# A change to a kernel

A Trainium2 kernel in raw Bass. Each change is traced through the code before it is run; then its result is given, and at the end why.

## The inputs

From the reference program:

~~~python
kernel_name = 'mk_cond_seq_d2_seqx_r8_71e28d'
~~~

The reference program's inputs, by name, type and shape:

~~~text
x: float32 [4, 256, 256]
cond_2048: float32 [4, 256]
mask_1x1xSxS_ff0: float32 [1, 1, 256, 256]
L0_cond_W_ada: float32 [512, 256]
L0_cond_b_ada: float32 [512]
L0_cond_Wq: float32 [256, 256]
L0_cond_Wkd: float32 [64, 256]
L0_cond_Wku: float32 [64, 64]
L0_cond_Wvu: float32 [64, 64]
L0_cond_Wo: float32 [256, 256]
L1_cond_Wqkv: float32 [768, 256]
L1_cond_q_bias: float32 [256]
L1_cond_v_bias: float32 [256]
L1_cond_scale_mul_log: float32 [1, 16, 1, 1]
L1_cond_Wproj: float32 [256, 256]
L1_cond_bproj: float32 [256]
L1_cond_Wada: float32 [1536, 256]
L1_cond_bada: float32 [1536]
L1_cond_Wfc1: float32 [1024, 256]
L1_cond_bfc1: float32 [1024]
L1_cond_Wfc2: float32 [256, 1024]
L1_cond_bfc2: float32 [256]
~~~

## The kernel

This version passes the check below. Parts that the changes do not touch are left out, as marked.

~~~python
import concourse.bass as bass
from concourse import mybir
from contextlib import ExitStack
B, T, C = 4, 256, 256
P = 128
NT, NC = T // P, C // P
H, D, HKV = 16, 16, 4
GROUP = 4
NG = H // GROUP
HID = 4 * C
NF = HID // P
SLOT = 64
STACK = 3 * D
KVW = HKV * D
QK0 = C + KVW
W0 = C + 2 * KVW
NEG = -1e30
LOWEST = -3e38
LN0_EPS, LN1_EPS = 1e-5, 1e-6
ADA0, ADA1 = 4, 8
NADA = ADA0 + ADA1
SB = 0
TB, NTB = 2, 3
OB = 5
MB = 6
PB = TB + 1
XB = 7
S_USES = (3, 4)
S_ALL = (S_USES[0] * NG, S_USES[1] * NG)
FILL_BLOCKS = (((0, 1), (2, 3), (8,), (4, 5), (6, 7), (12,)),
               ((0, 1), (8, 9), (2, 3), (10, 11), (4, 5), (12, 13), (6, 7), (14, 15)))
FILLS = (len(FILL_BLOCKS[0]), len(FILL_BLOCKS[1]))
FIRST_FILLS, FILLS_AHEAD = (3, 2), 5
FILL_BANK = (XB, SB + 1, XB, XB, XB, OB, XB, OB)
LAST_IN_PB = max(n for n in range(H) if TB + n % NTB == PB)
QKV_USES = (2, 3)
GB = (2, 3, 4, 6)
SEQ_P, SEQ_S = (11, 21, 1), 2
def build(nc, x, condT, w_adaT, w_ada1T, b_adaT, b_gamma, wqT, wkd, wkuvT, woT, wqkvT, q_bias, v_bias,
          scale_log, wprojT, bproj, wfc1T, bfc1T, wfc2T, bfc2, bias_q, bias_k, ident_d, rope_d, hide_q_d,
          hide_k_d, sel_d, out):
    f32, f32r, bf16 = mybir.dt.float32, mybir.dt.float32r, mybir.dt.bfloat16
    ALU, ACT, AX = mybir.AluOpType, mybir.ActivationFunctionType, mybir.AxisListType
    ctx = ExitStack()
    with ctx:
        def sb(name, shape, dt=f32):
            return ctx.enter_context(nc.sbuf_tensor(name, shape, dt))
        def sem(name):
            return ctx.enter_context(nc.semaphore(name))
        condT_sb = sb("condT_sb", [P, NC, B])
        w_ada_sb = sb("w_ada_sb", [P, NC, 2 * C])
        w_ada1_sb = sb("w_ada1_sb", [P, NC, 6 * C])
        b_ada_sb = sb("b_ada_sb", [P, NADA])
        b_gamma_sb = sb("b_gamma_sb", [B, 2 * C])
        w0_sb = sb("w0_sb", [P, NC, W0])
# ... lines 56 to 74 left out
        sel = sb("sel", [2 * GROUP, GROUP, P], f32r)
        bias_f = sb("bias_f", [P, 2, NT, T])
        bias_hi = sb("bias_hi", [P, 2, NT, T], f32r)
        bias_lo = sb("bias_lo", [P, 2, NT, T], f32r)
        biased_f = sb("biased_f", [P, 2, NT, T])
        biased_rows = sb("biased_rows", [P, 1])
        ones = sb("ones", [P, 1])
        biased_flag = sb("biased_flag", [1, 1], mybir.dt.int32)
        silu_e = sb("silu_e", [P, NC, B])
        silu_d = sb("silu_d", [P, NC, B])
        silu_r = sb("silu_r", [P, NC, B])
        siluT = sb("siluT", [P, NC, B])
        adaT = sb("adaT", [P, NADA, B])
        gamma_rows = sb("gamma_rows", [B, 2 * C])
        gamma = sb("gamma", [P, B, 2, C])
        gamma_dram = nc.dram_tensor("gamma_dram", [B, 2 * C], f32, kind="Internal").ap()
# ... lines 91 to 93 left out
        bg = sb("bg", [P, B, 2, C])
        ada_now = sb("ada_now", [P, NADA])
        stats = sb("stats", [P, NT, 6])
        mv = sb("mv", [P, NT, 2])
# ... lines 98 to 125 left out
        ps = ctx.enter_context(nc.psum_tensor("ps", [P, 8, 512], f32))
        cond_in, ada0_in, ident_in, w0_in = sem("cond_in"), sem("ada0_in"), sem("ident_in"), sem("w0_in")
        rope_in, ada1_in, hide_in, scale_in = sem("rope_in"), sem("ada1_in"), sem("hide_in"), sem("scale_in")
        mask_in, late_in = sem("mask_in"), sem("late_in")
        silu_exp, silu_ready, sm_ready, sm_min = sem("silu_exp"), sem("silu_ready"), sem("sm_ready"), sem("sm_min")
        dve_setup, setup_mm, pads_set = sem("dve_setup"), sem("setup_mm"), sem("pads_set")
        ada0_ready, w0_ready, consts_ready, ada1_ready = sem("ada0_ready"), sem("w0_ready"), sem("consts_ready"), sem("ada1_ready")
        rows_ready, gamma_stored, gamma_in, mask_ready = sem("rows_ready"), sem("gamma_stored"), sem("gamma_in"), sem("mask_ready")
        rows_counted, count_done, flag_ready = sem("rows_counted"), sem("count_done"), sem("flag_ready")
        x_first, x_rest = sem("x_first"), sem("x_rest")
        def per_layer(name, n=2):
            return [sem(f"{name}{L}") for L in range(n)]
# ... lines 138 to 143 left out
        stack_ready = per_layer("stack_ready")
        fill_done, fill_ready = per_layer("fill_done"), per_layer("fill_ready")
        max_cut, den_ready = per_layer("max_cut"), per_layer("den_ready")
        s_done, max_done, m_ready = per_layer("s_done"), per_layer("max_done"), per_layer("m_ready")
# ... lines 148 to 154 left out
        y_ready, y_stored = sem("y_ready"), sem("y_stored")
        ADA0_IN, W0_IN, ADA1_IN, HIDE_IN, MASK_IN, LATE_IN = 2 * 16, 3 * 16, 2 * 16, 3 * 16, 2 * 16, 11 * 16
        block = ctx.enter_context(nc.Block())
        x_v = x.rearrange("b (t p) c -> b p t c", p=P)
        out_v = out.rearrange("b (t p) c -> b p t c", p=P)
        def wide(w):
            return w.rearrange("(k p) n -> p k n", p=P)
        def rows(v):
            return v.partition_broadcast(P)
        @block.sync
        def _(sp):
            sp.dma_start(xs[:, 0], x_v[0]).then_inc(x_first, 16)
            sp.dma_start(w_ada_sb[:], wide(w_adaT)).then_inc(ada0_in, 16)
            sp.dma_start(w0_sb[:, :, 0:C], wide(wqT)).then_inc(w0_in, 16)
            sp.dma_start(rope[:], rope_d.rearrange("(t p) a d -> p t a d", p=P)).then_inc(rope_in, 16)
            sp.dma_start(w_ada1_sb[:], wide(w_ada1T)).then_inc(ada1_in, 16)
            sp.dma_start(b_gamma_sb[:], b_gamma.partition_broadcast(B)).then_inc(ada1_in, 16)
            sp.dma_start(hide_f[:, 0, :], hide_q_d).then_inc(hide_in, 16)
            sp.dma_start(hide_f[:, 1, :], hide_k_d).then_inc(hide_in, 16)
            sp.dma_start(sel_f[:], sel_d).then_inc(hide_in, 16)
            sp.dma_start(xs[:, 1:B].rearrange("p b t c -> p (b t) c"),
                         x[1:B].rearrange("b (t p) c -> p (b t) c", p=P)).then_inc(x_rest, 16)
            sp.dma_start(bias_f[:, 0], bias_q.rearrange("(t p) k -> p t k", p=P)).then_inc(mask_in, 16)
            sp.dma_start(bias_f[:, 1], bias_k.rearrange("(t p) k -> p t k", p=P)).then_inc(mask_in, 16)
            sp.dma_start(wo_sb[:], wide(woT)).then_inc(late_in, 16)
            sp.dma_start(wqkv_sb[:, 0, :], wqkvT[0:P, :]).then_inc(late_in, 16)
            sp.dma_start(wqkv_sb[:, 1, :], wqkvT[P:C, :]).then_inc(late_in, 16)
            sp.wait_ge(rows_ready, 1)
            sp.dma_start(gamma_dram, gamma_rows[:]).then_inc(gamma_stored, 16)
            sp.wait_ge(gamma_stored, 16)
            sp.dma_start(gamma[:].rearrange("p b a c -> p (b a c)"),
                         rows(gamma_dram.rearrange("b c -> (b c)"))).then_inc(gamma_in, 16)
            sp.dma_start(qv_bias_sb[:, 0], rows(q_bias)).then_inc(late_in, 16)
            sp.dma_start(qv_bias_sb[:, 1], rows(v_bias)).then_inc(late_in, 16)
            sp.dma_start(out_bias_sb[:, 0], rows(bproj)).then_inc(late_in, 16)
            sp.dma_start(out_bias_sb[:, 1], rows(bfc2)).then_inc(late_in, 16)
            sp.dma_start(wproj_sb[:], wide(wprojT)).then_inc(late_in, 16)
            sp.dma_start(bfc1_sb[:], bfc1T).then_inc(late_in, 16)
            sp.dma_start(wfc1_sb[:], wide(wfc1T)).then_inc(late_in, 16)
            sp.dma_start(wfc2_sb[:], wide(wfc2T)).then_inc(late_in, 16)
            with sp.Fori(0, B) as i:
                sp.wait_ge(y_ready, i * NT + NT)
                sp.dma_start(out_v[i], xs[:, i]).then_inc(y_stored, 16)
            sp.wait_ge(y_stored, B * 16)
        @block.gpsimd
        def _(pool):
# ... lines 201 to 205 left out
            def make_rstd(u, L):
                pool.wait_ge(var_ready[L], u + 1)
                pool.tensor_tensor(rstd[:, u], var_eps[:, u], minus_half[:], ALU.pow).then_inc(rstd_ready[L], 1)
            def prepare(u, L, before=None):
# ... lines 210 to 220 left out
                if L < 2:
# ... lines 222 to 229 left out
                    pool.wait_ge(raw_ready[L], (u + 1) * QKV_USES[L])
                    if before is not None:
                        pool.wait_ge(av_done[before[0]], (before[1] + 1) * NG)
                    if L == 0:
# ... lines 234 to 241 left out
            for b in range(1, B):
                make_rstd(b, 0)
            pool.wait_ge(late_in, LATE_IN)
            pool.wait_ge(gamma_in, 16)
            for b in range(B):
                pool.tensor_tensor(bg[:, b], out_bias_sb[:], gamma[:, b], ALU.mult).then_inc(bg_ready, 1)
            prepare(1, 0, (0, 0))
            with pool.Fori(1, B - 1) as i:
                prepare(i + 1, 0, (0, i))
                make_rstd(i - 1, 1)
# ... lines 252 to 255 left out
            make_rstd(B - 1, 1)
            with pool.Fori(1, B - 1) as i:
                prepare(i + 1, 1, (1, i))
                make_rstd(i - 1, 2)
            prepare(0, 2)
            make_rstd(B - 2, 2)
            make_rstd(B - 1, 2)
            with pool.Fori(0, B - 1) as i:
                prepare(i + 1, 2)
        @block.scalar
        def _(act):
# ... lines 267 to 276 left out
            def modulate(u, L):
                act.wait_ge(xnT_done[L], u + 1)
                at_scale = (0, ADA0, ADA0 + 2)[L]
                at_shift = (2, ADA0 + 4, ADA0 + 6)[L]
                for c in range(NC):
                    nc.scalar.activation(hT[:, c, :], ps[:, XB, c * T:(c + 1) * T], ACT.Identity,
                                         bias=ada_now[:, at_shift + c:at_shift + c + 1],
                                         scale=ada_now[:, at_scale + c:at_scale + c + 1]).then_inc(hT_ready[L], 1)
# ... lines 285 to 299 left out
            def take_fill(u, L, n):
                blocks = FILL_BLOCKS[L][n]
                act.wait_ge(fill_done[L], u * FILLS[L] + n + 1)
                nc.scalar.activation(qkT[:, blocks[0]:blocks[0] + len(blocks), :].rearrange("p j t -> p (j t)"),
                                     ps[:, FILL_BANK[n], 0:len(blocks) * T], ACT.Copy).then_inc(fill_ready[L], 1)
            def prepare(u, L):
                modulate(u, L)
                for n in range(QKV_USES[L]):
                    take_qkv(u, L, n)
                for n in range(FILLS_AHEAD):
                    take_fill(u, L, n)
            def take_projected(i, L):
                act.wait_ge(oc_done[L], i + 1)
                nc.scalar.activation(oT[:].rearrange("p c t -> p (c t)"), ps[:, MB, :],
                                     ACT.Copy).then_inc(oc_ready[L], 1)
            def take_outputs(i, L, g):
                act.wait_ge(av_done[L], i * NG + g + 1)
                nc.scalar.activation(oT_raw[:, g % 2, :], ps[:, OB, 0:T], ACT.Copy).then_inc(oT_evac[L], 1)
            def attention(i, L, before, u, LN):
                cols = 3 * P if L == 0 else 2 * T
                width = 3 * P if L == 0 else T
                for g in range(NG):
                    act.wait_ge(mT_done[L], i * NG + g + 1)
                    nc.scalar.activation(mT[:, g % 2, 0:width], ps[0:2 * GROUP, MB, 0:width],
                                         ACT.Copy).then_inc(mT_ready[L], 1)
                    if g == 1 and LN < 2:
                        take_qkv(u, LN, 1)
                    if g == 3 and LN == 1:
                        take_qkv(u, LN, 2)
                    for j in range(GROUP):
                        n = GROUP * g + j
                        act.wait_ge(st_done[L], i * H + n + 1)
                        nc.scalar.activation(prob[:, g % 2, j, 0:cols], ps[:, TB + n % NTB, 0:cols], ACT.Exp,
                                             scale=D ** -0.5 if L == 0 else 1.0).then_inc(exp_done[L], 1)
                        if (g, j) == (0, 0):
                            take_fill(i, L, 5)
                        if (g, j) == (0, 1):
                            modulate(u, LN)
                        if L == 1 and (g, j) in ((1, 1), (1, 2)):
                            take_fill(i, L, 5 + j)
                        if LN == 0 and g == 3 and j >= 1:
                            take_fill(u, LN, j - 1)
                    if g == 0 and before is not None:
                        take_projected(before[1], before[0])
                    if g == 0 and LN < 2:
                        take_qkv(u, LN, 0)
                    if g in (1, 2):
                        take_outputs(i, L, g - 1)
                if LN < 2:
                    for n in range(3 * (1 - LN), FIRST_FILLS[LN]):
                        take_fill(u, LN, n)
                take_outputs(i, L, NG - 2)
                if LN < 2:
                    take_fill(u, LN, FIRST_FILLS[LN])
                    take_fill(u, LN, FIRST_FILLS[LN] + 1)
                take_outputs(i, L, NG - 1)
                if LN < 2:
                    for n in range(FIRST_FILLS[LN] + 2, FILLS_AHEAD):
                        take_fill(u, LN, n)
            def mlp(i, last):
                for f in range(NF):
                    act.wait_ge(fc1_done, i * NF + f + 1)
                    nc.scalar.activation(gT[:, f, :], ps[:, GB[f % len(GB)], 0:T], ACT.Gelu_apprx_tanh,
                                         bias=bfc1_sb[:, f:f + 1]).then_inc(gelu_done, 1)
                if not last:
                    modulate(i + 1, 2)
            prepare(0, 0)
            attention(0, 0, None, 1, 0)
            with act.Fori(1, B - 1) as i:
                attention(i, 0, (0, i - 1), i + 1, 0)
            attention(B - 1, 0, (0, B - 2), 0, 1)
            attention(0, 1, (0, B - 1), 1, 1)
            with act.Fori(1, B - 1) as i:
                attention(i, 1, (1, i - 1), i + 1, 1)
            attention(B - 1, 1, (1, B - 2), 0, 2)
            take_projected(B - 1, 1)
            act.wait_ge(late_in, LATE_IN)
            with act.Fori(0, B - 1) as i:
                mlp(i, False)
            mlp(B - 1, True)
        @block.vector
        def _(dve):
            def chain(sem, u, per):
                n = [0]
                def step(ins):
                    n[0] += 1
                    ins.then_inc(sem, 1)
                    dve.wait_ge(sem, u * per + n[0])
                def finish():
                    assert n[0] == per, (sem, n[0], per)
                return step, finish
            setup = [0]
            def done(ins):
                setup[0] += 1
                ins.then_inc(dve_setup, 1)
                dve.wait_ge(dve_setup, setup[0])
# ... lines 396 to 399 left out
            done(nc.vector.reciprocal(silu_r[:], silu_d[:]))
            nc.vector.tensor_tensor(siluT[:], condT_sb[:], silu_r[:], ALU.mult).then_inc(silu_ready, 1)
            dve.wait_ge(scale_in, 16)
            nc.vector.tensor_scalar(sm_l[:], scale_sb[:], 4.605170185988092, None, ALU.min).then_inc(sm_min, 1)
            def take_ada(first, scales, end, bank, ready):
                part = adaT[:, first:end, :]
                done(nc.vector.tensor_tensor(part, ps[:, bank, first * B:end * B].rearrange("p (a b) -> p a b", b=B),
                                             b_ada_sb[:, first:end].unsqueeze(2).to_broadcast([P, end - first, B]),
                                             ALU.add))
                nc.vector.tensor_scalar(adaT[:, first:scales, :], adaT[:, first:scales, :],
                                        1.0, None, ALU.add).then_inc(ready, 1)
                dve.wait_ge(ready, 1)
            def take_w0():
                dve.wait_ge(setup_mm, 2)
                nc.vector.tensor_copy(w0_sb[:, :, C:W0], ps[:, 1, 0:NC * 2 * KVW].rearrange("p (k n) -> p k n", k=NC))\
                    .then_inc(w0_ready, 1)
            def constants():
                dve.wait_ge(ident_in, 16)
                dve.wait_ge(hide_in, HIDE_IN)
                nc.vector.tensor_copy(ident_b[:], ident[:]).then_inc(consts_ready, 1)
                nc.vector.tensor_copy(hide_q[:], hide_f[:, 0, :]).then_inc(consts_ready, 1)
                nc.vector.tensor_copy(hide_k[:], hide_f[:, 1, :]).then_inc(consts_ready, 1)
                nc.vector.tensor_copy(sel[:], sel_f[:]).then_inc(consts_ready, 1)
            def take_ada1():
                dve.wait_ge(ada1_in, ADA1_IN)
                dve.wait_ge(setup_mm, 3)
                nc.vector.tensor_tensor(gamma_rows[:], ps[0:B, 3, :], b_gamma_sb[:], ALU.add).then_inc(rows_ready, 1)
                take_ada(ADA0, ADA0 + 4, NADA, 2, ada1_ready)
            def mask_parts():
                nc.vector.tensor_copy(ident_r[:], ident[:])
                dve.wait_ge(mask_in, MASK_IN)
                done(nc.vector.tensor_scalar(bias_f[:], bias_f[:], LOWEST, None, ALU.max))
                done(nc.vector.tensor_copy(bias_hi[:], bias_f[:]))
                nc.vector.tensor_tensor(bias_lo[:], bias_f[:], bias_hi[:].bitcast(f32), ALU.subtract).then_inc(mask_ready, 1)
            def mask_count():
                done(nc.vector.tensor_scalar(biased_f[:], bias_f[:], 0.0, None, ALU.not_equal))
                nc.vector.tensor_reduce(biased_rows[:], biased_f[:].rearrange("p a t k -> p (a t k)"), AX.X,
                                        ALU.add).then_inc(rows_counted, 1)
            def norm_stats(u, L):
                step, finish = chain(stats_seq[L], u, SEQ_S)
                if L > 0:
                    dve.wait_ge(x_ready[L - 1], u * NT + NT)
                nc.vector.memset(wait_here[:], 0.0)
                for t in range(NT):
                    last = nc.vector.bn_stats(stats[:, t, :], xs[:, u, t, :])
                step(last)
                nc.vector.memset(wait_here[:], 0.0)
                for t in range(NT):
                    last = nc.vector.bn_aggr(mv[:, t, :], stats[:, t, :])
                step(last)
                nc.vector.tensor_copy(mean[:, u], mv[:, :, 0])
                nc.vector.tensor_scalar(var_eps[:, u], mv[:, :, 1], LN0_EPS if L == 0 else LN1_EPS, None,
                                        ALU.add).then_inc(var_ready[L], 1)
                finish()
            def norm_apply(u, L, step):
                if L == 2 and not isinstance(u, int):
                    dve.wait_ge(hT_ready[2], u * NC)
                step(nc.vector.tensor_copy(ada_now[:], adaT[:, :, u]))
                dve.wait_ge(rstd_ready[L], u + 1)
                for t in range(NT):
                    nc.vector.tensor_scalar(xn[:, t, :], xs[:, u, t, :], mean[:, u, t:t + 1], rstd[:, u, t:t + 1],
                                            ALU.subtract, ALU.mult).then_inc(xn_ready[L], 1)
            def put_stack(step, source, dst, hi2, lo_at=None):
                hi = dst(0)
                step(nc.vector.tensor_copy(hi.bitcast(f32r), source))
                last = nc.vector.tensor_copy(dst(hi2), hi)
                if lo_at is not None:
                    last = nc.vector.tensor_tensor(dst(lo_at), source, hi, ALU.subtract)
                return last
            def slots(t, first, count):
                return lambda at: stack[:, t, first:first + count, at * D:(at + 1) * D]
            def rope_stack(u, t, step):
                nh = H + HKV
                dve.wait_ge(raw_ready[0], u * QKV_USES[0] + t + 1)
                xv = qk[:, t, 0:QK0].rearrange("p (h d) -> p h d", d=D)
                av = qk_a[:, t, 0:QK0].rearrange("p (h d) -> p h d", d=D)
                bv = qk_b[:, t, 0:QK0].rearrange("p (h d) -> p h d", d=D)
                cos = rope[:, t, 0, :].unsqueeze(1).to_broadcast([P, nh, D])
                nc.vector.tensor_tensor(av, xv, cos, ALU.mult)
                for lo, hi in ((0, D // 2), (D // 2, 0)):
                    sin = rope[:, t, 1, lo:lo + D // 2].unsqueeze(1).to_broadcast([P, nh, D // 2])
                    last = nc.vector.tensor_tensor(bv[:, :, lo:lo + D // 2], xv[:, :, hi:hi + D // 2], sin, ALU.mult)
                step(last)
                step(nc.vector.tensor_tensor(av, av, bv, ALU.add))
                for a in range(2):
                    src_q = qk_a[:, t, 0:C].rearrange("p (g a r d) -> p g a r d", a=2, r=4, d=D)[:, :, a]
                    dst_q = stack[:, t, 0:H, :].rearrange("p (g r a) s -> p g r a s", a=2, r=4)[:, :, :, a, :]
                    put_stack(step, src_q, lambda at: dst_q[:, :, :, at * D:(at + 1) * D], 2, 1)
                src_k = qk_a[:, t, C:QK0].rearrange("p (b a d) -> p b a d", a=2, d=D)
                dst_k = stack[:, t, H:2 * H, :].rearrange("p (b r) s -> p b r s", r=H // 2)[:, :, 0:2, :]
                put_stack(step, src_k, lambda at: dst_k[:, :, :, at * D:(at + 1) * D], 1, 2).then_inc(stack_ready[0], 1)
            def head_squares(u, t, step):
                dve.wait_ge(squares_ready, u * NT + t + 1)
                step(nc.vector.tensor_reduce(ss[:, t, :], qk_a[:, t, :].rearrange("p (h d) -> p h d", d=D),
                                             AX.X, ALU.add))
# ... lines 495 to 505 left out
            def norm_stack(t, step):
                step(nc.vector.tensor_tensor(
                    qk_b[:, t, :].rearrange("p (h d) -> p h d", d=D), qk[:, t, :].rearrange("p (h d) -> p h d", d=D),
                    rs[:, t, :].unsqueeze(2).to_broadcast([P, 2 * H, D]), ALU.mult))
                src_q = qk_b[:, t, 0:C].rearrange("p (h d) -> p h d", d=D)
                src_k = qk_b[:, t, C:2 * C].rearrange("p (h d) -> p h d", d=D)
                put_stack(step, src_q, slots(t, 0, H), 2).then_inc(stack_ready[1], 1)
                put_stack(step, src_k, slots(t, H, H), 1).then_inc(stack_ready[1], 1)
            def maxima(i, L, g, uses):
                for n in uses:
                    s = S_USES[L] * g + n
                    dve.wait_ge(s_done[L], i * S_ALL[L] + s + 1)
                    heads, t, nh = score_use(L, g, n)
                    nc.vector.tensor_reduce(negmax[:, heads:heads + nh, t],
                                            ps[:, SB + s % 2, :].rearrange("p (h k) -> p h k", h=nh),
                                            AX.X, ALU.max, negate=True).then_inc(max_done[L], 1)
            def cut_maxima(i, L, g):
                dve.wait_ge(max_done[L], i * S_ALL[L] + S_USES[L] * (g + 1))
                nm = negmax[:, GROUP * g:GROUP * (g + 1), :].rearrange("p h t -> p t h")
                nc.vector.tensor_copy(m_parts[:, g, :, :, 0].bitcast(f32r), nm).then_inc(max_cut[L], 1)
                dve.wait_ge(max_cut[L], i * NG + g + 1)
                nc.vector.tensor_tensor(m_parts[:, g, :, :, 1], nm, m_parts[:, g, :, :, 0],
                                        ALU.subtract).then_inc(m_ready[L], 1)
            def divide(i, L, g):
                dve.wait_ge(otr_done[L], i * NG + g + 1)
                ov = ps[:, MB, 0:2 * P].rearrange("p (t h s) -> p t h s", t=NT, h=GROUP)
                nc.vector.reciprocal(den[:], ov[:, :, :, D]).then_inc(den_ready[L], 1)
                dve.wait_ge(den_ready[L], i * NG + g + 1)
                for t in range(NT):
                    og = o[:, t, g * GROUP * D:(g + 1) * GROUP * D]
                    ogv, ovv = og.rearrange("p (h d) -> p h d", d=D), ov[:, t, :, 0:D]
                    dv = den[:, t, :].unsqueeze(2).to_broadcast([P, GROUP, D])
                    if L == 1:
                        ogv = og.rearrange("p (b a d) -> p a b d", a=2, d=D)
                        ovv = ovv.rearrange("p (a b) d -> p a b d", a=2)
                        dv = den[:, t, :].rearrange("p (a b) -> p a b", a=2).unsqueeze(3).to_broadcast([P, 2, 2, D])
                    last = nc.vector.tensor_tensor(ogv, ovv, dv, ALU.mult)
                last.then_inc(o_ready[L], 1)
# ... lines 544 to 550 left out
                                            ALU.mult).then_inc(scaled_ready[1], 1)
                    dve.wait_ge(scaled_ready[1], i + 1)
                    new = scaled[:]
                for t in range(NT):
                    nc.vector.tensor_tensor(xs[:, i, t, :], xs[:, i, t, :], new[:, t, :],
                                            ALU.add).then_inc(x_ready[L], 1)
            def prepare(u, L):
                norm_stats(u, L)
                dve.wait_ge(ada0_in, ADA0_IN)
                dve.wait_ge(setup_mm, 1)
                take_ada(0, 2, ADA0, 0, ada0_ready)
                take_w0()
                step, finish = chain(pre_seq[L], u, SEQ_P[L])
                norm_apply(u, L, step)
                dve.wait_ge(rope_in, 16)
                dve.wait_ge(pads_set, 4)
                for t in range(NT):
                    rope_stack(u, t, step)
                finish()
                constants()
                take_ada1()
                dve.wait_ge(sm_ready, 1)
            def attention(i, L, before, u, LN):
                pre, pre_finish = chain(pre_seq[LN], u, SEQ_P[LN])
                uses = S_USES[L]
                maxima(i, L, 1, range(0, 2))
                norm_apply(u, LN, pre)
                if before is not None:
                    divide(before[1], before[0], NG - 1)
                maxima(i, L, 1, range(2, uses))
                cut_maxima(i, L, 1)
                if before is None:
                    norm_stats(2, 0)
                maxima(i, L, 2, range(uses))
                cut_maxima(i, L, 2)
                if before is None:
                    norm_stats(3, 0)
                if LN == 0:
                    dve.wait_ge(fill_done[L], (i + 1) * FILLS[L])
                    rope_stack(u, 0, pre)
                if LN == 1:
                    head_squares(u, 0, pre)
                if LN == 1:
                    head_squares(u, 1, pre)
                maxima(i, L, 3, range(uses))
                cut_maxima(i, L, 3)
                divide(i, L, 0)
                if LN == 0:
                    rope_stack(u, 1, pre)
                if LN == 1:
                    head_norms(pre)
                    dve.wait_ge(fill_done[L], (i + 1) * FILLS[L])
                    norm_stack(0, pre)
                    norm_stack(1, pre)
                pre_finish()
                divide(i, L, 1)
                if before is not None:
                    residual(before[1], before[0], PB)
                if LN < 2:
                    maxima(u, LN, 0, range(S_USES[LN]))
                    cut_maxima(u, LN, 0)
                divide(i, L, 2)
                if before is None:
                    mask_parts()
                    mask_count()
                if before is not None:
                    norm_stats(before[1], before[0] + 1)
            def mlp(i, last):
                if not last:
                    pre, pre_finish = chain(pre_seq[2], i + 1, SEQ_P[2])
                    norm_apply(i + 1, 2, pre)
                    pre_finish()
                dve.wait_ge(xb_ready[2], i + 1)
                for t in range(NT):
                    dve.wait_ge(fc2_done, i * NT + t + 1)
                    nc.vector.tensor_tensor(scaled[:, t, :], ps[:, SB + t, 0:C], gamma[:, i, 1, :], ALU.mult)\
                        .then_inc(scaled_ready[2], 1)
                    dve.wait_ge(scaled_ready[2], i * NT + t + 1)
                    nc.vector.tensor_tensor(xs[:, i, t, :], scaled[:, t, :], xs[:, i, t, :],
                                            ALU.add).then_inc(y_ready, 1)
            dve.wait_ge(x_first, 16)
            prepare(0, 0)
            dve.wait_ge(x_rest, 16)
            norm_stats(1, 0)
            maxima(0, 0, 0, range(S_USES[0]))
            cut_maxima(0, 0, 0)
            attention(0, 0, None, 1, 0)
            with dve.Fori(1, B - 1) as i:
                attention(i, 0, (0, i - 1), i + 1, 0)
            dve.wait_ge(count_done, 1)
            nc.vector.tensor_scalar(biased_flag[:], ps[0:1, TB, 0:1], 1.0, None, ALU.min).then_inc(flag_ready, 1)
            dve.wait_ge(gamma_in, 16)
            attention(B - 1, 0, (0, B - 2), 0, 1)
            attention(0, 1, (0, B - 1), 1, 1)
            with dve.Fori(1, B - 1) as i:
                attention(i, 1, (1, i - 1), i + 1, 1)
            attention(B - 1, 1, (1, B - 2), 0, 2)
            divide(B - 1, 1, NG - 1)
            residual(B - 1, 1, OB)
            norm_stats(B - 1, 2)
            with dve.Fori(0, B - 1) as i:
                mlp(i, False)
            mlp(B - 1, True)
        @block.tensor
        def _(pe):
            mm, tr = nc.tensor.matmul, nc.tensor.transpose
            def ada_product(first, end, w_sb, cond, bank, col):
                for a in range(first, end):
                    for k in range(NC):
                        at = col + (a - first) * P
                        last = mm(ps[:, bank, a * B:(a + 1) * B], w_sb[:, k, at:at + P], cond[:, k, :],
                                  start=k == 0, stop=k == NC - 1)
                return last
            def setup_layer0():
                pe.wait_ge(cond_in, 16)
                pe.wait_ge(ada0_in, ADA0_IN)
                ada_product(0, ADA0, w_ada_sb, condT_sb, 0, 0).then_inc(setup_mm, 1)
                pe.wait_ge(w0_in, W0_IN)
                for k in range(NC):
                    last = mm(ps[:, 1, k * 2 * KVW:(k + 1) * 2 * KVW], wkd_sb[:, k * P:(k + 1) * P], wkuv_sb[:],
                              start=True, stop=True)
                last.then_inc(setup_mm, 1)
                pe.wait_ge(ident_in, 16)
            def setup_layer1():
                pe.wait_ge(silu_ready, 1)
                pe.wait_ge(ada1_in, ADA1_IN)
                ada_product(ADA0, NADA, w_ada1_sb, siluT, 2, 2 * C)
                for k in range(NC):
                    last = mm(ps[0:B, 3, :], siluT[:, k, :], w_ada1_sb[:, k, 0:2 * C],
                              start=k == 0, stop=k == NC - 1)
                last.then_inc(setup_mm, 1)
            def transposed_norm(u, L, before=None):
                if before is not None:
                    pe.wait_ge(fill_ready[before[0]], before[1] * FILLS[before[0]] + FILLS_AHEAD)
                for t in range(NT):
                    pe.wait_ge(xn_ready[L], u * NT + t + 1)
                    for c in range(NC):
                        last = tr(ps[:, XB, c * T + t * P:c * T + (t + 1) * P], xn[:, t, c * P:(c + 1) * P], ident[:])
                last.then_inc(xnT_done[L], 1)
            def project_qkv(u, L, n, before=None):
                if n == 0:
                    pe.wait_ge(hT_ready[L], u * NC + NC)
                if n > 0:
                    pe.wait_ge(raw_ready[L], u * QKV_USES[L] + n)
                if n == 2:
                    pe.wait_ge(fill_ready[before[0]], (before[1] + 1) * FILLS[before[0]])
                w = w0_sb if L == 0 else wqkv_sb
                if L == 0:
                    parts = ((n, 0, 0, W0),)
                elif n < NT:
                    parts = ((n, 0, 0, 2 * C),)
                else:
                    parts = tuple((t, t * C, 2 * C, 3 * C) for t in range(NT))
                for t, col, n0, n1 in parts:
                    for c in range(NC):
                        last = mm(ps[:, XB, col:col + n1 - n0], hT[:, c, t * P:(t + 1) * P], w[:, c, n0:n1],
                                  start=c == 0, stop=c == NC - 1)
                last.then_inc(qkv_done[L], 1)
            def transposed_stacks(u, L, n, other=None):
                if n == 0:
                    if L == 0:
                        pe.wait_ge(stack_ready[0], u * NT + NT)
                    else:
                        pe.wait_ge(stack_ready[1], (u + 1) * 2 * NT)
                        pe.wait_ge(lo_ready, (u + 1) * 2 * NT)
                    pe.wait_ge(raw_ready[L], (u + 1) * QKV_USES[L])
                elif n == 1:
                    if other is not None:
                        pe.wait_ge(max_done[other[0]], (other[1] + 1) * S_ALL[other[0]])
                elif n == FILLS_AHEAD:
                    if L == 0 and isinstance(u, int) and u == 0:
                        pass
                    elif not isinstance(u, int) or u > 0:
                        pe.wait_ge(oT_evac[L], u * NG)
                    else:
                        pe.wait_ge(oT_evac[0], B * NG)
                elif n == FILLS_AHEAD + 1:
                    if other[0] < 2:
                        pe.wait_ge(raw_ready[other[0]], other[1] * QKV_USES[other[0]] + NT)
                    else:
                        pe.wait_ge(hT_ready[2], other[1] * NC + NC)
                elif n == FILLS_AHEAD + 2:
                    pe.wait_ge(fill_ready[L], u * FILLS[L] + FILLS_AHEAD + 1)
                else:
                    pe.wait_ge(fill_ready[L], u * FILLS[L] + n)
                for j, blk in enumerate(FILL_BLOCKS[L][n]):
                    for t in range(NT):
                        last = tr(ps[:, FILL_BANK[n], j * T + t * P:j * T + (t + 1) * P],
                                  stack[:, t, 2 * blk:2 * blk + 2, :].rearrange("p h s -> p (h s)"), ident[:])
                last.then_inc(fill_done[L], 1)
            def place(L, h):
                h = head_at(L, h)
                if L == 0:
                    return (h // 8) * 4 + h % 4, H // 2 + 4 * (h // 8), SLOT * ((h // 4) % 2)
                return h // 2, H // 2 + h // 2, SLOT * (h % 2)
            def scores(i, L, g, n, masked):
                s = S_USES[L] * g + n
                if n == 0:
                    pe.wait_ge(fill_ready[L], i * FILLS[L] + fills_for(L, g))
                if s >= 2 or not isinstance(i, int) or i > 0:
                    pe.wait_ge(max_done[L], i * S_ALL[L] + s - 1)
                elif L == 1:
                    pe.wait_ge(max_done[0], B * S_ALL[0])
                bank = ps[:, SB + s % 2, :]
                heads, t, nh = score_use(L, g, n)
                keys = P if L == 0 and t == 0 else T
                if L == 0:
                    hide = hide_q[:, 0:P] if t == 0 else hide_q[:, P:3 * P]
                    mm(bank, ident_b[:], hide.unsqueeze(1).to_broadcast([P, nh, keys]), start=True, stop=False)
                elif masked:
                    for j, part in enumerate((bias_hi, bias_lo)):
                        mm(bank, ident_r[:], part[:, 0, t, :].unsqueeze(1).to_broadcast([P, nh, keys]),
                           start=j == 0, stop=False)
                for j in range(nh):
                    qb, kb, half = place(L, heads + j)
                    last = mm(bank[:, j * keys:(j + 1) * keys],
                              qkT[half:half + STACK, qb, t * P:(t + 1) * P],
                              qkT[half:half + STACK, kb, 0:keys], start=not masked,
                              stop=not masked or j == nh - 1)
                last.then_inc(s_done[L], 1)
            def transposed_maxima(i, L, g, before):
                pe.wait_ge(m_ready[L], i * NG + g + 1)
                if g == 0 and before is not None:
                    pe.wait_ge(o_ready[before[0]], before[1] * NG + NG - 1)
                if g == 1 and before is not None:
                    pe.wait_ge(oc_ready[before[0]], before[1] + 1)
                if g == 3:
# ... lines 778 to 782 left out
            def scores_T(i, L, g, j, masked):
# ... lines 784 to 788 left out
                qb, kb, half = place(L, n)
                bank = ps[:, TB + n % NTB, :]
                if L == 0:
                    mm(bank[:, 0:3 * P], ident_b[:], hide_k[:], start=True, stop=False)
# ... lines 793 to 805 left out
            def outputs(i, L, g, before):
                if g == 0:
                    pe.wait_ge(v_ready[L], i + 1)
                if g == 0:
                    pe.wait_ge(fill_ready[L], (i + 1) * FILLS[L])
                if g > 0:
                    pe.wait_ge(oT_evac[L], i * NG + g)
                pe.wait_ge(exp_done[L], i * H + GROUP * (g + 1))
                for kt in range(2):
                    q0 = P if L == 0 and kt == 1 else 0
                    for j in range(GROUP):
                        vh = g if L == 0 else head_at(L, GROUP * g + j)
                        last = mm(ps[2 * D * j:2 * D * (j + 1), OB, q0:T], vaug[L][:, kt, vh, :],
                                  prob[:, g % 2, j, kt * T:kt * T + T - q0], start=kt == 0, stop=kt == 1)
                last.then_inc(av_done[L], 1)
            def transposed_outputs(i, L, g, after=None):
                pe.wait_ge(oT_evac[L], i * NG + g + 1)
                if g < 2:
                    pe.wait_ge(mT_ready[L], i * NG + g + 3)
                elif after is not None:
                    pe.wait_ge(mT_ready[after[0]], after[1] * NG + 1)
                else:
                    pe.wait_ge(o_ready[L], i * NG + g)
                for t in range(NT):
                    last = tr(ps[:, MB, t * P:(t + 1) * P], oT_raw[:, g % 2, t * P:(t + 1) * P], ident[:])
                last.then_inc(otr_done[L], 1)
            def prepare(u, L):
                transposed_norm(u, L)
                pe.wait_ge(w0_ready, 1)
                for n in range(QKV_USES[L]):
                    project_qkv(u, L, n)
                setup_layer1()
                for n in range(FILLS_AHEAD):
                    transposed_stacks(u, L, n)
                pe.wait_ge(consts_ready, 4)
                pe.wait_ge(ada1_ready, 1)
            def gathered_outputs(i, L):
                pe.wait_ge(o_ready[L], i * NG + NG)
                for c in range(NC):
                    for t in range(NT):
                        last = tr(ps[:, MB, c * T + t * P:c * T + (t + 1) * P], o[:, t, c * P:(c + 1) * P], ident[:])
                last.then_inc(oc_done[L], 1)
            def project_outputs(i, L, after=None):
                pe.wait_ge(oc_ready[L], i + 1)
                if after is None:
                    bank = OB
                    pe.wait_ge(oT_evac[L], i * NG + NG)
                else:
                    bank = PB
                    pe.wait_ge(exp_done[after[0]], after[1] * H + LAST_IN_PB + 1)
                w = wo_sb if L == 0 else wproj_sb
                for t in range(NT):
                    for c in range(NC):
                        last = mm(ps[:, bank, t * C:(t + 1) * C], oT[:, c, t * P:(t + 1) * P], w[:, c, :],
                                  start=c == 0, stop=c == NC - 1)
                last.then_inc(proj_done[L], 1)
            def attention(i, L, before, u, LN, masked=True, masked_next=True):
                uses = S_USES[L]
                for g in range(NG):
                    transposed_maxima(i, L, g, before)
                    if g + 1 < NG:
                        scores(i, L, g + 1, 0, masked)
                        scores(i, L, g + 1, 1, masked)
                    if g == 1 and LN < 2:
                        project_qkv(u, LN, 1, (L, i))
                    if g == 3 and LN == 1:
                        project_qkv(u, LN, 2, (L, i))
                    for j in range(GROUP):
                        if g >= 2 and j == 1:
                            transposed_outputs(i, L, g - 2)
                        scores_T(i, L, g, j, masked)
                        if g + 1 < NG and j < uses - 2:
                            scores(i, L, g + 1, 2 + j, masked)
                        if (g, j) == (0, 0):
                            transposed_stacks(i, L, 5, (LN, u))
                        if (g, j) == (0, 1):
                            transposed_norm(u, LN, (L, i))
                        if (g, j) == (0, 0) and before is not None:
                            transposed_outputs(before[1], before[0], NG - 1, (L, i))
                        if L == 1 and (g, j) in ((1, 1), (1, 2)):
                            transposed_stacks(i, L, 5 + j, (LN, u))
                        if LN == 0 and g == 3 and j >= 1:
                            transposed_stacks(u, LN, j - 1, (L, i))
                    if g == 0 and before is not None:
                        gathered_outputs(before[1], before[0])
                    if g == 0 and LN < 2:
                        project_qkv(u, LN, 0, (L, i))
                    if g in (1, 2):
                        outputs(i, L, g - 1, before)
                if before is not None:
                    project_outputs(before[1], before[0], (L, i))
                if LN < 2:
                    for n in range(3 * (1 - LN), FIRST_FILLS[LN]):
                        transposed_stacks(u, LN, n, (L, i))
                outputs(i, L, NG - 2, before)
                if LN < 2:
                    for n in range(S_USES[LN]):
                        scores(u, LN, 0, n, masked_next)
                        if n == 1:
                            transposed_stacks(u, LN, FIRST_FILLS[LN])
                    transposed_stacks(u, LN, FIRST_FILLS[LN] + 1)
                transposed_outputs(i, L, NG - 2)
                if before is not None:
                    pe.wait_ge(x_ready[before[0]], (before[1] + 1) * NT)
                outputs(i, L, NG - 1, before)
                if LN < 2:
                    for n in range(FIRST_FILLS[LN] + 2, FILLS_AHEAD):
                        transposed_stacks(u, LN, n)
            def mlp(i, last_one):
                pe.wait_ge(hT_ready[2], i * NC + NC)
                for f in range(NF):
                    if f >= len(GB):
                        pe.wait_ge(gelu_done, i * NF + f - len(GB) + 1)
                    for c in range(NC):
                        last = mm(ps[:, GB[f % len(GB)], 0:T], wfc1_sb[:, c, f * P:(f + 1) * P], hT[:, c, :],
                                  start=c == 0, stop=c == NC - 1)
                    last.then_inc(fc1_done, 1)
                if not last_one:
                    transposed_norm(i + 1, 2)
                else:
                    pe.wait_ge(scaled_ready[2], i * NT)
                for t in range(NT):
                    for f in range(NF):
                        if t == 0:
                            pe.wait_ge(gelu_done, i * NF + f + 1)
                        last = mm(ps[:, SB + t, 0:C], gT[:, f, t * P:(t + 1) * P], wfc2_sb[:, f, :],
                                  start=f == 0, stop=f == NF - 1)
                    last.then_inc(fc2_done, 1)
            setup_layer0()
            prepare(0, 0)
            for n in range(S_USES[0]):
                scores(0, 0, 0, n, True)
            attention(0, 0, None, 1, 0)
            pe.wait_ge(late_in, LATE_IN)
            with pe.Fori(1, B - 1) as i:
                attention(i, 0, (0, i - 1), i + 1, 0)
            pe.wait_ge(mask_ready, 1)
            pe.wait_ge(rows_counted, 1)
            mm(ps[0:1, TB, 0:1], biased_rows[:], ones[:], start=True, stop=True).then_inc(count_done, 1)
            pe.wait_ge(flag_ready, 1)
            biased = nc.tensor.value_load(biased_flag[0:1, 0:1], min_val=0, max_val=1)
            def layer1(masked):
                attention(B - 1, 0, (0, B - 2), 0, 1, True, masked)
                attention(0, 1, (0, B - 1), 1, 1, masked, masked)
                with pe.Fori(1, B - 1) as i:
                    attention(i, 1, (1, i - 1), i + 1, 1, masked, masked)
                attention(B - 1, 1, (1, B - 2), 0, 2, masked, masked)
            with pe.If(biased):
                layer1(True)
            with pe.Else():
                layer1(False)
            transposed_outputs(B - 1, 1, NG - 1)
            gathered_outputs(B - 1, 1)
            project_outputs(B - 1, 1)
            with pe.Fori(0, B - 1) as i:
                mlp(i, False)
            mlp(B - 1, True)
def score_use(L, g, n):
    if L == 0:
        return (GROUP * g, 0, GROUP) if n == 0 else (GROUP * g + 2 * (n - 1), 1, 2)
    return GROUP * g + 2 * (n // 2), n % 2, 2
def fills_for(L, g):
    return FILLS[0] // 2 * (1 + g // 2) if L == 0 else 2 * (g + 1)
def head_at(L, n):
    return n if L == 0 else n // GROUP * GROUP + (0, 2, 1, 3)[n % GROUP]
def kernel(x, cond_2048, mask_1x1xSxS_ff0, L0_cond_W_ada, L0_cond_b_ada, L0_cond_Wq, L0_cond_Wkd, L0_cond_Wku,
           L0_cond_Wvu, L0_cond_Wo, L1_cond_Wqkv, L1_cond_q_bias, L1_cond_v_bias, L1_cond_scale_mul_log,
           L1_cond_Wproj, L1_cond_bproj, L1_cond_Wada, L1_cond_bada, L1_cond_Wfc1, L1_cond_bfc1, L1_cond_Wfc2,
           L1_cond_bfc2):
    import numpy as np
    import concourse.bacc as bacc
    from concourse.bass_utils import run_bass_kernel_spmd
    def arr(a):
        return np.ascontiguousarray(np.asarray(a))
# ... lines 980 to 995 left out
    arrays = {
# ... lines 997 to 999 left out
        "w_ada1T": arr(wada.T),
        "b_adaT": arr(np.concatenate([arr(L0_cond_b_ada), bada[2 * C:]]).reshape(NADA, P).T),
        "b_gamma": bada[0:2 * C],
        "wqT": arr(arr(L0_cond_Wq).T),
# ... lines 1004 to 1015 left out
        "bfc2": arr(L1_cond_bfc2),
        "bias_q": mask,
        "bias_k": arr(mask.T),
        "ident_d": np.eye(P, dtype=np.float32),
        "rope_d": rope,
# ... lines 1021 to 1025 left out
    aps = {n: nc.dram_tensor("in_" + n, a.shape, mybir.dt.from_np(a.dtype), kind="ExternalInput").ap()
           for n, a in arrays.items()}
    out = nc.dram_tensor("out_0", (B, T, C), mybir.dt.float32, kind="ExternalOutput").ap()
# ... lines 1029 to 1032 left out
~~~

## The check

Each version is built for the chip and then run in the instruction-level simulator with its race detector on. The run must end, and the outputs must be finite and agree with the reference within bounds. A version can fail by a data race, a semaphore race, a deadlock, NaN or inf, wrong values, a read of memory that it has not written, or a refusal by the build. The simulator fills memory that was never written with NaN and refuses most reads of bytes that still belong to an earlier tile.

## Change 1, to the kernel above

~~~diff
--- before.py
+++ after.py
@@ -172,10 +172,10 @@
             sp.dma_start(hide_f[:, 0, :], hide_q_d).then_inc(hide_in, 16)
             sp.dma_start(hide_f[:, 1, :], hide_k_d).then_inc(hide_in, 16)
             sp.dma_start(sel_f[:], sel_d).then_inc(hide_in, 16)
+            sp.dma_start(bias_f[:, 0], bias_q.rearrange("(t p) k -> p t k", p=P)).then_inc(mask_in, 16)
+            sp.dma_start(bias_f[:, 1], bias_k.rearrange("(t p) k -> p t k", p=P)).then_inc(mask_in, 16)
             sp.dma_start(xs[:, 1:B].rearrange("p b t c -> p (b t) c"),
                          x[1:B].rearrange("b (t p) c -> p (b t) c", p=P)).then_inc(x_rest, 16)
-            sp.dma_start(bias_f[:, 0], bias_q.rearrange("(t p) k -> p t k", p=P)).then_inc(mask_in, 16)
-            sp.dma_start(bias_f[:, 1], bias_k.rearrange("(t p) k -> p t k", p=P)).then_inc(mask_in, 16)
             sp.dma_start(wo_sb[:], wide(woT)).then_inc(late_in, 16)
             sp.dma_start(wqkv_sb[:, 0, :], wqkvT[0:P, :]).then_inc(late_in, 16)
             sp.dma_start(wqkv_sb[:, 1, :], wqkvT[P:C, :]).then_inc(late_in, 16)
@@ -420,11 +420,13 @@
                 nc.vector.tensor_copy(hide_q[:], hide_f[:, 0, :]).then_inc(consts_ready, 1)
                 nc.vector.tensor_copy(hide_k[:], hide_f[:, 1, :]).then_inc(consts_ready, 1)
                 nc.vector.tensor_copy(sel[:], sel_f[:]).then_inc(consts_ready, 1)
-            def take_ada1():
+            def take_gamma():
                 dve.wait_ge(ada1_in, ADA1_IN)
                 dve.wait_ge(setup_mm, 3)
                 nc.vector.tensor_tensor(gamma_rows[:], ps[0:B, 3, :], b_gamma_sb[:], ALU.add).then_inc(rows_ready, 1)
-                take_ada(ADA0, ADA0 + 4, NADA, 2, ada1_ready)
+            def take_ada1():
+                dve.wait_ge(setup_mm, 4)
+                take_ada(ADA0, ADA0 + 4, NADA, OB, ada1_ready)
             def mask_parts():
                 nc.vector.tensor_copy(ident_r[:], ident[:])
                 dve.wait_ge(mask_in, MASK_IN)
@@ -435,6 +437,9 @@
                 done(nc.vector.tensor_scalar(biased_f[:], bias_f[:], 0.0, None, ALU.not_equal))
                 nc.vector.tensor_reduce(biased_rows[:], biased_f[:].rearrange("p a t k -> p (a t k)"), AX.X,
                                         ALU.add).then_inc(rows_counted, 1)
+            def take_flag():
+                dve.wait_ge(count_done, 1)
+                nc.vector.tensor_scalar(biased_flag[:], ps[0:1, TB, 0:1], 1.0, None, ALU.min).then_inc(flag_ready, 1)
             def norm_stats(u, L):
                 step, finish = chain(stats_seq[L], u, SEQ_S)
                 if L > 0:
@@ -568,7 +573,8 @@
                     rope_stack(u, t, step)
                 finish()
                 constants()
-                take_ada1()
+                take_gamma()
+                mask_parts()
                 dve.wait_ge(sm_ready, 1)
             def attention(i, L, before, u, LN):
                 pre, pre_finish = chain(pre_seq[LN], u, SEQ_P[LN])
@@ -585,6 +591,7 @@
                 cut_maxima(i, L, 2)
                 if before is None:
                     norm_stats(3, 0)
+                    take_ada1()
                 if LN == 0:
                     dve.wait_ge(fill_done[L], (i + 1) * FILLS[L])
                     rope_stack(u, 0, pre)
@@ -611,8 +618,7 @@
                     cut_maxima(u, LN, 0)
                 divide(i, L, 2)
                 if before is None:
-                    mask_parts()
-                    mask_count()
+                    take_flag()
                 if before is not None:
                     norm_stats(before[1], before[0] + 1)
             def mlp(i, last):
@@ -634,11 +640,10 @@
             norm_stats(1, 0)
             maxima(0, 0, 0, range(S_USES[0]))
             cut_maxima(0, 0, 0)
+            mask_count()
             attention(0, 0, None, 1, 0)
             with dve.Fori(1, B - 1) as i:
                 attention(i, 0, (0, i - 1), i + 1, 0)
-            dve.wait_ge(count_done, 1)
-            nc.vector.tensor_scalar(biased_flag[:], ps[0:1, TB, 0:1], 1.0, None, ALU.min).then_inc(flag_ready, 1)
             dve.wait_ge(gamma_in, 16)
             attention(B - 1, 0, (0, B - 2), 0, 1)
             attention(0, 1, (0, B - 1), 1, 1)
@@ -671,14 +676,16 @@
                               start=True, stop=True)
                 last.then_inc(setup_mm, 1)
                 pe.wait_ge(ident_in, 16)
-            def setup_layer1():
+            def gamma_products():
                 pe.wait_ge(silu_ready, 1)
                 pe.wait_ge(ada1_in, ADA1_IN)
-                ada_product(ADA0, NADA, w_ada1_sb, siluT, 2, 2 * C)
                 for k in range(NC):
                     last = mm(ps[0:B, 3, :], siluT[:, k, :], w_ada1_sb[:, k, 0:2 * C],
                               start=k == 0, stop=k == NC - 1)
                 last.then_inc(setup_mm, 1)
+            def setup_layer1():
+                pe.wait_ge(fill_ready[0], FILLS[0])
+                ada_product(ADA0, NADA, w_ada1_sb, siluT, OB, 2 * C).then_inc(setup_mm, 1)
             def transposed_norm(u, L, before=None):
                 if before is not None:
                     pe.wait_ge(fill_ready[before[0]], before[1] * FILLS[before[0]] + FILLS_AHEAD)
@@ -834,11 +841,11 @@
                 pe.wait_ge(w0_ready, 1)
                 for n in range(QKV_USES[L]):
                     project_qkv(u, L, n)
-                setup_layer1()
+                gamma_products()
                 for n in range(FILLS_AHEAD):
                     transposed_stacks(u, L, n)
                 pe.wait_ge(consts_ready, 4)
-                pe.wait_ge(ada1_ready, 1)
+                pe.wait_ge(rows_ready, 1)
             def gathered_outputs(i, L):
                 pe.wait_ge(o_ready[L], i * NG + NG)
                 for c in range(NC):
@@ -890,6 +897,9 @@
                         gathered_outputs(before[1], before[0])
                     if g == 0 and LN < 2:
                         project_qkv(u, LN, 0, (L, i))
+                    if g == 1 and before is None:
+                        setup_layer1()
+                        pe.wait_ge(ada1_ready, 1)
                     if g in (1, 2):
                         outputs(i, L, g - 1, before)
                 if before is not None:
@@ -936,13 +946,13 @@
             for n in range(S_USES[0]):
                 scores(0, 0, 0, n, True)
             attention(0, 0, None, 1, 0)
-            pe.wait_ge(late_in, LATE_IN)
-            with pe.Fori(1, B - 1) as i:
-                attention(i, 0, (0, i - 1), i + 1, 0)
             pe.wait_ge(mask_ready, 1)
             pe.wait_ge(rows_counted, 1)
             mm(ps[0:1, TB, 0:1], biased_rows[:], ones[:], start=True, stop=True).then_inc(count_done, 1)
+            pe.wait_ge(late_in, LATE_IN)
             pe.wait_ge(flag_ready, 1)
+            with pe.Fori(1, B - 1) as i:
+                attention(i, 0, (0, i - 1), i + 1, 0)
             biased = nc.tensor.value_load(biased_flag[0:1, 0:1], min_val=0, max_val=1)
             def layer1(masked):
                 attention(B - 1, 0, (0, B - 2), 0, 1, True, masked)
~~~

### Trace

1. The hunks, in order.
- Sync: both `bias_f` loads (`mask_in`) move ahead of the `xs[:, 1:B]` load (`x_rest`).
- Vector: `take_ada1` splits into `take_gamma` (bank 3, `setup_mm` 3, `rows_ready`) and `take_ada1` (bank OB=5, `setup_mm` 4, `ada1_ready`).
- Vector: new `take_flag` (`count_done`, bank TB=2, `biased_flag`, `flag_ready`).
- Vector `prepare`: now calls `take_gamma` and `mask_parts`.
- Vector `attention` with `before is None`: `take_ada1` follows `norm_stats(3, 0)`; `take_flag` replaces `mask_parts` and `mask_count` at the end.
- Vector main: `mask_count` precedes `attention(0, 0, None, 1, 0)`; the old flag lines go.
- Tensor: `gamma_products` keeps bank 3; `setup_layer1` waits on `fill_ready[0]` and writes OB. `prepare` waits on `rows_ready` instead of `ada1_ready`. `setup_layer1` and an `ada1_ready` wait come at g == 1.
- Tensor main: the count matmul and the `flag_ready` wait move before the first loop; `value_load` stays after it.

2. DMA order. Does any wait count on completion order? `mask_in` reaches 32 only from its two loads, and `x_rest` reaches 16 from one load. Vector waits `MASK_IN` = 32 in `mask_parts` and `x_rest` 16 before `norm_stats(1, 0)`. Both loads precede sync's first wait, `sp.wait_ge(rows_ready, 1)`, so neither waits for Vector. Even that wait is met by `take_gamma`, which comes before `mask_parts`. Closed.

3. `setup_mm` counts. Tensor increments: `ada_product` in `setup_layer0` gives 1, the w0 products give 2, `gamma_products` gives 3, `setup_layer1` gives 4. Vector waits for 1, 2, 3, 4 in that order. One engine increments and the count only grows. `dve_setup` is numbered by the Python counter inside `done`. The moved calls are all outside loops: two in `mask_parts`, one in `mask_count`, one in the late `take_ada`, traced in issue order. The numbers stay consistent.

4. Bank 3. `gamma_products` writes `ps[0:B, 3, :]`, and `take_gamma` reads it and increments `rows_ready` on completion. The first later write to bank 3 is `scores_T` for n = 1 in `attention(0, 0)`. Tensor has passed `pe.wait_ge(rows_ready, 1)` by then. Bank 2 no longer has a setup product, so losing the `ada1_ready` wait exposes nothing there. Did that wait also guard bank 0 or 1? Bank 0 is read by the first `take_ada`, bank 1 by `take_w0`; the former completes through `done` before the latter's `w0_ready`, and Tensor waits `w0_ready` in `prepare`. Closed. `consts_ready` 4 is still waited for.

5. Bank OB in `attention(0, 0)`. Users before: `transposed_stacks(0, 0, 5)` writes it (`FILL_BANK[5]` = OB) at (g, j) = (0, 0), and Scalar `take_fill(0, 0, 5)` reads it. `setup_layer1` waits `fill_ready[0]` >= 6. Scalar gives 5 in `prepare` and the sixth is that fill, so the read is over. Fills of unit 1 start only at g = 3, so none can be mistaken for the sixth.

6. After the products. `ada_product(4, 12, ...)` writes columns 16 to 47 of OB, each group k=0 start, k=1 stop, one group at a time. The Trainium skill's PSUM page says a start clears has-written bits over the bank's quadrants, not data; no older group is still accumulating, so sums stand. Vector reads columns `first * B:end * B` = 16:48, a match. The next OB write is `outputs(0, 0, 0, None)`, after `pe.wait_ge(ada1_ready, 1)`. `ada1_ready` comes from the second Vector operation, issued after `done` has waited out the PSUM read. No collision. `siluT` and `w_ada1_sb` were waited for in `gamma_products` on the same queue.

7. Can Tensor's stop at the end of g = 1 deadlock with Vector? Vector must reach `take_ada1` through maxima of g = 1, `norm_apply(1, 0)`, maxima of g = 2, and `norm_stats(3, 0)`. Uses of g = 2 are s = 6, 7, 8. Tensor issues `scores(…, 2, 0)` and `(…, 2, 1)` at the start of g = 1 and `(…, 2, 2)` at j = 0, since `j < uses - 2` holds for j = 0. All precede the stop. s = 8 needs `max_done` 7, given by Vector's maximum of s = 6. `norm_apply(1, 0)` needs `rstd_ready[0]` 2, from Pool after `norm_stats(1, 0)`; Pool's `make_rstd(1, 0)` stands before its `late_in` wait. `fill_done` is waited for after `take_ada1` and is already 6. No cycle in printed lines; `scores_T` and `transposed_maxima` are partly left out.

8. `adaT` moved reads. `norm_apply` copies `adaT[:, :, u]`, all 12 entries. For u = 1 entries 4 to 11 are now not yet produced by `take_ada1`. Is that a first read of unwritten bytes? In both versions `norm_apply(0, 0)` already copies all 12 entries before `take_ada1`, so either a left-out line fills `adaT` or such a copy is tolerated. The filling line is unseen. Layer 0 `modulate` uses columns 0, 1 (scale) and 2, 3 (shift) only, so stale entries do not reach a result. Next, `norm_apply(2, 0)` and `norm_apply(0, 1)` come after `dve.wait_ge(ready, 1)`, so layers 1 and 2 see true values. The u = 1 copy finished through `step`, so the later write does not overtake it.

9. Mask chain. `ident_r` and `bias_f` work now runs in `prepare` after `constants`, which waited `ident_in`. `bias_f` is completed by `done` before `bias_hi`; `bias_hi` by `done` before `bias_lo`. `mask_count` reads `bias_f` later, completes `biased_f` by `done`, then reduces into `biased_rows` with `rows_counted`. Tensor waits `mask_ready` 1 and `rows_counted` 1 before the matmul. The writer of `ones` is left out; Tensor has by then waited on work that follows Vector's setup and Pool's first rows.

10. Count matmul in bank 2. Last occupants are `scores_T` for n = 15 (2 + 15 % 3 = 2) and Scalar's exponential read. `outputs(0, 0, 3)` waits `exp_done[0]` >= 16, so all reads are over. Bank 2 is next written by `attention(1, 0)`, after `pe.wait_ge(flag_ready, 1)`, so Vector's read is over. No collision.

11. Vector stops in `take_flag` before `attention(0, 0)` returns. Does Tensor still need Vector to reach its count matmul? Its last parts: `transposed_outputs(0, 0, 2)` needs `o_ready[0]` >= 2, from divides 0 and 1. `scores(1, 0, 0, n)` need `max_done` 11, 12, 13; maxima of g = 3 give 12, and `maxima(1, 0, 0)` follows before `divide(2)`. `outputs(3)` needs `oT_evac` 3 and exponentials from Scalar. The `x_ready` wait is skipped for `before is None`. The count is issued before the `late_in` wait. No cycle.

12. `value_load` reads `biased_flag` after the loop, with `flag_ready` passed before it. The flag is written once, since `take_flag` sits under `before is None`, met only by the first attention. The removed post-loop Vector lines had no other dependants; the `gamma_in` wait stays.

13. Weighing. The riskiest access is the layer 1 product in OB between fill 5 and the first output product. It closes by `pe.wait_ge(fill_ready[0], FILLS[0])` before and `pe.wait_ge(ada1_ready, 1)` after. The remaining doubt is the initial content of `adaT` and the left-out lines. The forecast is that the version passes.

Verdict before the run: it passes the check (chance of passing: 90 in 100).

### Result

The version passed the check.

## Why change 1 passed

A near version deadlocked:

~~~text
DeadlockException: Deadlock detected!
simulate(): machine quiescent with 57 timeline(s) still parked — deadlock:
  core 0 I-1144: parked on SemWait { wait: SyncWait { sync_type: semaphore, id: 115, ant_name: Some("setup_mm"), wait_mode: sem_ge_imm, wait_value: Some(4), wait_reg: None }, receive_overhead_ns: 7 }
  core 0 I-119: parked on SemWait { wait: SyncWait { sync_type: semaphore, id: 142, ant_name: Some("var_ready0"), wait_mode: sem_ge_imm, wait_value: Some(4), wait_reg: None }, receive_overhead_ns: 35 }
[cut]
~~~

From that version to this one:

~~~diff
--- before.py
+++ after.py
@@ -588,9 +588,9 @@
                 if before is None:
                     norm_stats(2, 0)
-                    take_ada1()
                 maxima(i, L, 2, range(uses))
                 cut_maxima(i, L, 2)
                 if before is None:
                     norm_stats(3, 0)
+                    take_ada1()
                 if LN == 0:
                     dve.wait_ge(fill_done[L], (i + 1) * FILLS[L])
~~~

The place where it could most easily have broken is the wait loop between Vector and Tensor in `attention(0, 0, None, 1, 0)`. Tensor issues `setup_layer1()` only at the end of g == 1. Before that, at j == 0 of g == 1, it issues `scores(0, 0, 2, 2)`, where s = 3 * 2 + 2 = 8. The line `pe.wait_ge(max_done[L], i * S_ALL[L] + s - 1)` then asks for 7. The maxima of g = 0 and g = 1 give only 6, so the seventh is the first maximum of g = 2.

This version calls `take_ada1()` after `maxima(i, L, 2, range(uses))`, so the seventh arrives and Tensor reaches the products that raise `setup_mm` to 4. The near version called it before those maxima. Vector parked on `setup_mm` at 4, as the message prints. Tensor's park on `max_done` at 7 is likely, since its line is cut. The other printed park, `var_ready0` at 4, fits: `norm_stats(3, 0)` came after the stuck call, so only units 0, 1 and 2 had been counted, and Pool's `make_rstd(3, 0)` waited.

The rule comes from the code: a wait must not precede, on its own queue, an increment that the awaited work needs. Bank OB is held by `fill_ready[0]` at 6 before the products and `ada1_ready` after them.

The trace in hindsight. The forecast was right. Step 7 decided it: it found that s = 8 needs `max_done` 7, given by the maximum of s = 6, and that Vector passes the g = 2 maxima before `take_ada1`. The near version's deadlock confirms that dependence. Step 13 named the OB access as the riskiest; the near run shows that the placement checked in step 7 was at least as delicate. Steps 8 and 9 left open what fills `adaT` and `ones` first, and step 7 left `scores_T` and `transposed_maxima` open; the pass settles these for the simulator only. A chip run was not run.

To carry over. When a setup product moves into the middle of a pipelined phase, list what the producing engine must pass before it, and check that each increment it needs comes before the consumer's new wait on the consumer's own queue.
